# A change to a kernel

A Trainium2 kernel in raw Bass. Each change is traced through the code before it is run; then its result is given, and at the end why.

## The inputs

From the reference program:

~~~python
kernel_name = 'mk_flamingo_gated_d2_seqx_r4_c77a97'
~~~

The reference program's inputs, by name, type and shape:

~~~text
x: float32 [8, 256, 1024]
ctx_4096: float32 [8, 256, 1024]
g_xattn: float32 [2]
g_ffn: float32 [2]
L0_xattn_wq: float32 [1024, 1024]
L0_xattn_wk: float32 [256, 1024]
L0_xattn_wv: float32 [256, 1024]
L0_xattn_wo: float32 [1024, 1024]
L0_xattn_ln_w: float32 [1024]
L0_ffn_W_base: float32 [1024, 1024]
L0_ffn_b_base: float32 [1024]
L0_ffn_enc0: float32 [32, 1024]
L0_ffn_enc1: float32 [8, 1024]
L0_ffn_coefs0: float32 [3, 1024, 32]
L0_ffn_coefs1: float32 [3, 1024, 8]
L0_ffn_mask0: bool [3, 1024, 32]
L0_ffn_mask1: bool [3, 1024, 8]
L1_xattn_Wq: float32 [256, 256]
L1_xattn_bq: float32 [256]
L1_xattn_Wk: float32 [256, 256]
L1_xattn_bk: float32 [256]
L1_xattn_Wv: float32 [256, 256]
L1_xattn_bv: float32 [256]
L1_xattn_proj_k: float32 [1024, 64]
L1_xattn_proj_v: float32 [1024, 64]
L1_xattn_Wm: float32 [256, 256]
L1_xattn_bm: float32 [256]
L1_ffn_weight: float32 [1024, 1024]
~~~

## The kernel

This version passes the check below. Parts that the changes do not touch are left out, as marked.

~~~python
from contextlib import ExitStack
import numpy as np
import concourse.bass as bass
from concourse import mybir
F32 = mybir.dt.float32
F32R = mybir.dt.float32r
BF16 = mybir.dt.bfloat16
U8 = mybir.dt.uint8
U32 = mybir.dt.uint32
ALU = mybir.AluOpType
ACT = mybir.ActivationFunctionType
AX_X = mybir.AxisListType.X
ABSMAX = bass.bass_isa.ReduceOp.absmax
P = 128
B, S, D = 8, 256, 1024
TT = S // P
KT = D // P
# ... lines 18 to 26 left out
R0, R1, NE = 32, 8, 3
RR = R0 + R1
# ... lines 29 to 38 left out
def hold(engine, sh):
    engine.sem_inc(sh.held, 1)
# ... lines 41 to 45 left out
        def sb(name, shape, dt=F32):
            return es.enter_context(nc.sbuf_tensor("z_" + name, shape, dt))
# ... lines 48 to 50 left out
        self.scale = sb("scale", [P, 2])
# ... lines 52 to 54 left out
        self.rstd = sb("rstd", [P, B, TT])
# ... lines 56 to 60 left out
        self.sb = sb
    def scale_of(self, nc, dve, m, done):
        dve.wait_ge(self.all_done, done)
        at = 3 * (done - 1)
# ... lines 65 to 87 left out
def setup_stage(nc, ctx, g_xattn, g_ffn):
    sh = Shared()
    sh.ident = ctx.enter_context(nc.sbuf_tensor("ident", [P, P], F32))
    sh.gates = ctx.enter_context(nc.sbuf_tensor("gates", [P, 4], F32))
    sh.gate_raw = ctx.enter_context(nc.sbuf_tensor("gate_raw", [P, 4], F32))
    sh.minus_half = ctx.enter_context(nc.sbuf_tensor("minus_half", [P, 4], F32))
    sh.ident_done = ctx.enter_context(nc.semaphore("ident_done"))
    sh.held = ctx.enter_context(nc.semaphore("held"))
    sh.gates_loaded = ctx.enter_context(nc.semaphore("gates_loaded"))
# ... lines 97 to 113 left out
        self.hi, self.lo = self.both[:, 0], self.both[:, 1]
class Rows:
    def __init__(self, nc, es):
        self.batches = es.enter_context(nc.sbuf_tensor("rows", [P, 2, TT, D], F32))
        self.blocks = [self.batches[:, u, t, :] for u in range(2) for t in range(TT)]
        self.wo_loaded = [es.enter_context(nc.semaphore(f"rows_wo_loaded{n}")) for n in range(4)]
        self.wo_high = es.enter_context(nc.semaphore("rows_wo_high"))
        self.wo_split = es.enter_context(nc.semaphore("rows_wo_split"))
        self.o_loaded = es.enter_context(nc.semaphore("rows_o_loaded"))
def context_stage(nc, sh, c, scratch, wq, first_x, first_norm):
    SLOTS, GROUP = 4, B // 2
# ... lines 125 to 132 left out
    with ExitStack() as es:
        sems = []
        es.callback(lambda: free_semaphores(nc, sems))
        def sb(name, shape, dt=F32):
            return es.enter_context(nc.sbuf_tensor("c_" + name, shape, dt))
        def sem(name):
            sems.append(nc.alloc_semaphore("c_" + name))
            return sems[-1]
        raw = sb("raw", [P, SLOTS, D])
# ... lines 142 to 238 left out
        def _(pe):
# ... lines 240 to 244 left out
            def key_parts(b):
# ... lines 246 to 248 left out
                for kt in range(KT):
                    if kt % QK == 0:
                        pe.wait_ge(raw_lo, ctx_chunk(b, kt // QK) + 1)
                    for half in range(HALF0):
                        cols = slice(half * P, (half + 1) * P)
# ... lines 254 to 257 left out
            def value_parts(b, t):
                u, rows = b % 2, slice(t * P, (t + 1) * P)
# ... lines 260 to 316 left out
        def _(dve):
# ... lines 318 to 327 left out
            def low_wq(kt):
                n = wq_chunk(kt)
                dve.wait_ge(raw_hi, n + 1)
                nc.vector.scalar_tensor_tensor(wq.lo[:, kt, :], raw[:, n % SLOTS, :], ln_w[:, kt:kt + 1], plain(wq.hi)[:, kt, :],
                                               op0=ALU.mult, op1=ALU.subtract).then_inc(raw_lo, 1)
            def low_keys(b):
                for half in range(HALF0):
                    dve.wait_ge(k_high, HALF0 * b + half + 1)
# ... lines 336 to 344 left out
            def finish_v1(b):
# ... lines 346 to 348 left out
                for odd in range(2):
                    lo, hi = odd * NK1, (odd + 1) * NK1
# ... lines 351 to 372 left out
            for b in range(B):
# ... lines 374 to 388 left out
                else:
                    dve.wait_ge(colsum_full, 1)
                    nc.vector.tensor_copy(colsum[0:1, :], psM[0:1, 0:NK1]).then_inc(colsum_copied, 1)
                    nc.vector.tensor_copy(colsum_v[0:1, :, :], psM[0:1, NK1:MID].unsqueeze(1).broadcast_to([1, 2, NK1])
# ... lines 393 to 401 stand in the diff
                    first_norm.moments_of(dve, u, first_x[:, u])
                mid(b, 0)
# ... lines 404 to 407 left out
        def _(act):
            def high_weight(n, part, hi):
                kts = slice(QK * part, QK * (part + 1))
                act.wait_ge(raw_loaded[n % SLOTS], 16 * (n // SLOTS + 1))
                nc.scalar.copy(hi[:, kts, 0:KV0], raw[:, n % SLOTS, :].rearrange("p (k o) -> p k o", k=QK)).then_inc(raw_hi, 1)
            def high_ctx(b, part):
                n, u, kts = ctx_chunk(b, part), b % 2, slice(QK * part, QK * (part + 1))
# ... lines 415 to 417 left out
                nc.scalar.copy(cT_hi[:, u, kts, :].rearrange("p k s -> p (k s)"), raw[:, n % SLOTS, :]).then_inc(raw_hi, 1)
            def high_wq(kt):
                n = wq_chunk(kt)
                act.wait_ge(raw_loaded[n % SLOTS], 16 * (n // SLOTS + 1))
                nc.scalar.mul(wq.hi[:, kt, :], raw[:, n % SLOTS, :], ln_w[:, kt:kt + 1]).then_inc(raw_hi, 1)
            def high_keys(b):
                if b >= 2:
                    act.wait_ge(out_stored[b % 2], 64 * (b // 2))
                for half in range(HALF0):
                    act.wait_ge(psK_full, HALF0 * b + half + 1)
                    nc.scalar.mul(k0_hi[:, b % 2, half, :], psK[:, half, 0:S], HD0 ** -0.5).then_inc(k_high, 1)
# ... lines 429 to 449 left out
class Norm:
    def __init__(self, nc, es, name, sh):
        def sb(n, shape):
            return es.enter_context(nc.sbuf_tensor(f"{name}_{n}", shape, F32))
        def sem(n):
            return es.enter_context(nc.semaphore(f"{name}_{n}"))
        self.nc, self.sh = nc, sh
        self.stats = sb("stats", [P, TT, 2, 6])
        self.moments = sb("moments", [P, TT, 2])
        self.tmp = sb("tmp", [P, 4, TT])
        self.rstd = sb("rstd", [P, TT])
        self.stats_done = sem("stats_done")
        self.moments_done = sem("moments_done")
        self.rstd_steps = sem("rstd_steps")
        self.normed = sem("normed")
    def stats_of(self, x, t):
        for h in range(2):
            last = self.nc.vector.bn_stats(self.stats[:, t, h, :], x[:, t, h * HALF_N:(h + 1) * HALF_N])
        return last
    def moments_of(self, dve, b, x, last_tile_only=False):
        nc = self.nc
        for t in range(TT - 1 if last_tile_only else 0, TT):
            last = self.stats_of(x, t)
        last.then_inc(self.stats_done, 1)
        self.aggregate(dve, b)
# ... lines 475 to 481 left out
    STEPS, STEPS_RMS = 2, 6
    def rstd_of(self, pool, b, rms):
        nc, tmp = self.nc, self.tmp
        steps = self.STEPS_RMS if rms else self.STEPS
        var, half = self.moments[:, :, 1], self.sh.minus_half[:, 0:TT]
        done = [0]
        def step(instruction):
            instruction.then_inc(self.rstd_steps, 1)
            done[0] += 1
            pool.wait_ge(self.rstd_steps, steps * b + done[0])
        pool.wait_ge(self.moments_done, b + 1)
# ... lines 493 to 502 left out
        nc.gpsimd.tensor_tensor(tmp[:, 3, :], tmp[:, 2, :], tmp[:, 0, :], ALU.mult).then_inc(self.rstd_mid, 1)
        pool.wait_ge(self.rstd_mid, b + 1)
        step(nc.gpsimd.tensor_tensor(self.rstd[:, :], tmp[:, 3, :], half, ALU.pow))
    def normalise(self, dve, b, x, out, steps):
        dve.wait_ge(self.rstd_steps, steps * b + steps)
        for t in range(TT):
            last = self.nc.vector.tensor_scalar(out[:, t, :], x[:, t, :], self.moments[:, t, 0:1],
                                                self.rstd[:, t:t + 1], ALU.subtract, ALU.mult)
        last.then_inc(self.normed, 1)
class StreamNorm(Norm):
    def __init__(self, nc, es, name, sh):
        super().__init__(nc, es, name, sh)
        self.mean = es.enter_context(nc.sbuf_tensor(f"{name}_mean", [P, B, TT], F32))
        self.var = es.enter_context(nc.sbuf_tensor(f"{name}_var", [P, B, TT], F32))
        self.rstds = es.enter_context(nc.sbuf_tensor(f"{name}_rstds", [P, B, TT], F32))
# ... lines 518 to 520 left out
    def keep(self, dve, b):
        nc, at = self.nc, bass.ds(b, 1)
        dve.wait_ge(self.moments_done, b + 1)
        hold(dve, self.sh)
        nc.vector.tensor_copy(self.mean[:, at, :].rearrange("p b t -> p (b t)"), self.moments[:, :, 0])
        nc.vector.tensor_copy(self.var[:, at, :].rearrange("p b t -> p (b t)"), self.moments[:, :, 1]).then_inc(self.kept, 1)
    def rstd_of_batch(self, pool, b):
        nc, rstd = self.nc, self.rstds[:, bass.ds(b, 1), :].rearrange("p b t -> p (b t)")
        pool.wait_ge(self.kept, b + 1)
        hold(pool, self.sh)
        nc.gpsimd.tensor_tensor(self.tmp[:, 0, :], self.var[:, bass.ds(b, 1), :].rearrange("p b t -> p (b t)"),
                                self.eps[:, :], ALU.add).then_inc(self.rstd_steps, 1)
        pool.wait_ge(self.rstd_steps, 2 * b + 1)
        nc.gpsimd.tensor_tensor(rstd, self.tmp[:, 0, :], self.sh.minus_half[:, 0:TT], ALU.pow).then_inc(self.rstd_steps, 1)
    def normalise_tile(self, b, t, x, out):
        at = bass.ds(b, 1)
        self.nc.vector.tensor_scalar(out[:, t, :], x[:, t, :], self.mean[:, at, t], self.rstds[:, at, t],
                                     ALU.subtract, ALU.mult).then_inc(self.normed, 1)
def plain(tile):
    return tile.bitcast(F32)
def attn0_stage(nc, sh, c, scratch, wq, rows, norm):
# ... lines 542 to 563 stand in the diff
        k_stack = sb("k_stack", [P, 2, NKV0, S], F32R)
        v0 = sb("v0", [P, 2, TT, KV0])
# ... lines 566 to 569 left out
        recip_head = sb("recip_head", [P, 2, TT, JH0])
        recip = sb("recip", [P, 2, TT, JH0, HD0])
# ... lines 572 to 591 stand in the diff
        scores_full, max_ready, exp_done = sem("scores_full"), sem("max_ready"), sem("exp_done")
        psT_full = [sem(f"psT_full{p}") for p in range(2)]
# ... lines 594 to 598 left out
        coefs_loaded = sem("coefs_loaded")
# ... lines 600 to 604 left out
        def _(sp):
            for h in range(2):
# ... lines 607 to 614 stand in the diff
                                 scratch[name][bass.ds(b, 1)].rearrange("b (g c) s -> c (b g) s", c=HD0)
# ... lines 616 to 623 stand in the diff
                        sp.dma_start(plain(q_stack)[part * HD0:(part + 1) * HD0, tiles, j, :],
                                     plain(src)[j * HD0:(j + 1) * HD0, tiles, :]).then_inc(q_stacked[h], 16)
            def store_quad(b, h):
                sp.wait_ge(o_ready, KT * b + QUAD * (h + 1) + 1)
# ... lines 628 to 641 stand in the diff
                    sp.dma_start(table(quarter, part), rows_of_table[part, :, :, quarter * QUARTER:(quarter + 1) * QUARTER]
                                 ).then_inc(table_loaded[quarter % 2], 16)
# ... lines 644 to 650 stand in the diff
                    sp.wait_ge(o_stored[h], 17)
                sp.dma_start(rows.batches[:, 0].rearrange("p t (k s) -> p (t k) s", s=S),
                             scratch["o"][0].rearrange("(k p) s -> p k s", p=P)).then_inc(rows.o_loaded, 16)
            def body(i, final):
                for u in range(2):
                    b = 2 * i + u
# ... lines 657 to 663 stand in the diff
                        for quarter in range(2, 4):
                            load_wo(2 * quarter)
                            load_wo(2 * quarter + 1)
# ... lines 667 to 676 stand in the diff
                        sp.wait_ge(o_ready, KT * b + 1)
# ... lines 678 to 684 stand in the diff
            with sp.Fori(0, PAIRS - 1) as i:
# ... lines 686 to 688 left out
            sp.dma_start(scratch["update"], update[:, :]).then_inc(update_stored, 16)
# ... lines 690 to 693 left out
        def _(pool):
            def spread_reciprocals(b, t):
                pool.wait_ge(head_ready, KT * b + t + 1)
# ... lines 697 to 756 stand in the diff
                    pe.wait_ge(q_stacked[t // QUAD], 16 * QUAD_DMAS * (b + 1) + 1)
                if n == 0:
                    pe.wait_ge(kv_loaded[u], 16 * 5 * (i + 1))
                for j in range(JH0):
                    last = nc.tensor.matmul(psS[:, 2 * (n % 2) + j // 2, (j % 2) * S:(j % 2 + 1) * S],
# ... lines 762 to 771 left out
            def values(b, u, t):
# ... lines 773 to 783 left out
                for s in range(TT):
                    last = nc.tensor.transpose(psO[:, 1, s * P:(s + 1) * P],
# ... lines 786 to 802 stand in the diff
                last = nc.tensor.matmul(psQ[0:RR, 0:QUARTER], wsum[:, kt, :], table(quarter, kt // QUAD)[:, kt % QUAD, :],
# ... lines 804 to 808 left out
            def body(i, final):
                for u in range(2):
                    b = 2 * i + u
                    more = not (final and u == 1)
                    for n in range(UNITS):
                        pe.wait_ge(exp_done, UNITS * b + n + 1)
                        if n + 2 < UNITS:
                            scores(b, i, u, n + 2)
# ... lines 817 to 822 stand in the diff
                            query_step(b + 1, 1 - u, n)
                        else:
                            for quarter, kt in update_steps.get(n, ()):
                                update_part(quarter, kt)
                    values(b, u, KT - 1)
# ... lines 828 to 831 left out
        def _(dve):
# ... lines 833 to 853 stand in the diff
                nc.vector.tensor_reduce(negmax[:, n % 2, :], psS[:, bank:bank + 2, :].rearrange("p a (j k) -> p (a j) k", k=S),
# ... lines 855 to 861 stand in the diff
                    dve.wait_ge(o_stored[t // QUAD], 16 * b + 1)
                dve.wait_ge(psO_full, KT * b + t + 1)
# ... lines 864 to 873 stand in the diff
                dve.wait_ge(masked_done, 1)
                nc.vector.tensor_tensor(wsum[:, :, :], coefs[:, 0, :, :], coefs[:, 1, :, :], ALU.add).then_inc(masked_done, 1)
                dve.wait_ge(masked_done, 2)
                nc.vector.tensor_tensor(wsum[:, :, :], wsum[:, :, :], coefs[:, 2, :, :], ALU.add).then_inc(summed, 1)
            def copy_update(quarter):
                dve.wait_ge(update_full, quarter + 1)
                nc.vector.tensor_scalar(update[:, quarter * QUARTER:(quarter + 1) * QUARTER], psQ[0:RR, 0:QUARTER], 0.5, None, ALU.mult
                                        ).then_inc(update_copied, 1)
            def body(i, final):
                for u in range(2):
# ... lines 884 to 893 stand in the diff
                                                  psT[:, 0, :].rearrange("p (j q) -> p j q", j=JH0)).then_inc(psT_copied[0], 1)
# ... lines 895 to 898 left out
                        if n + 2 < UNITS:
# ... lines 900 to 920 stand in the diff
                        low_of_wo(KT - 1)
# ... lines 922 to 925 left out
        def _(act):
            act.sem_inc(psT_copied[1], 1)
            def exponentials(b, n):
                act.wait_ge(max_ready, UNITS * b + n + 1)
                t, qb = n // TT, n % TT
                for j in range(JH0):
                    last = nc.scalar.activation(prob[:, n % 2, j, :],
                                                psS[:, 2 * (n % 2) + j // 2, (j % 2) * S:(j % 2 + 1) * S], ACT.Exp,
# ... lines 934 to 937 left out
            def body(i, final):
                for u in range(2):
                    b = 2 * i + u
                    more = not (final and u == 1)
# ... lines 942 to 955 left out
def mid_stage(nc, sh, c, scratch, quant, w_out, w_ffn, rows, stream, x2_norm, attn1_bias):
    ident = sh.ident
    STEPS, STACK = 2 * B, 3 * RR
    with ExitStack() as es:
        sems = []
        es.callback(lambda: free_semaphores(nc, sems))
        def sb(name, shape, dt=F32):
            return es.enter_context(nc.sbuf_tensor("m_" + name, shape, dt))
        def sem(name):
            sems.append(nc.alloc_semaphore("m_" + name))
            return sems[-1]
# ... lines 967 to 969 left out
        at = -(-nc.sbuf_base // 32) * 32
# ... lines 971 to 983 left out
        norm = Norm(nc, es, "m_norm", sh)
# ... lines 985 to 1079 left out
        def _(pool):
            nc.gpsimd.memset(x2_norm.eps[:, :], LN_EPS).then_inc(x2_norm.eps_filled, 1)
            pool.wait_ge(x2_norm.eps_filled, 1)
            for kt in range(KT):
                for h in range(2):
                    cols = slice(h * HALF_N, (h + 1) * HALF_N)
# ... lines 1086 to 1109 left out
        def _(pe):
            def products(s, t, h):
                u, w = s % 2, (w_out if s < B else w_ffn)
                rows_t, cols = slice(t * P, (t + 1) * P), slice(h * HALF_N, (h + 1) * HALF_N)
# ... lines 1114 to 1159 left out
        def _(dve):
            def low_of_o(s):
                src = rows.batches[:, 0].rearrange("p t (k s) -> p (t k) s", s=S) if s == 0 else plain(a_lo)[:, s % 2]
                for n in range(4):
                    cols = slice(2 * n, 2 * n + 2)
# ... lines 1165 to 1167 left out
            def low_of_x(f):
                s = B + f
                for n in range(4):
                    cols = slice(2 * n, 2 * n + 2)
# ... lines 1172 to 1175 left out
            def evict(s, t, h):
                cols = slice(h * HALF_N, (h + 1) * HALF_N)
# ... lines 1178 to 1184 left out
            def moments(f):
# ... lines 1186 to 1188 left out
            def normalise(f):
                if f == 0:
                    dve.wait_ge(x1_stored[0], 16 * (B // 2))
                else:
                    dve.wait_ge(psT_full, 4 * f)
                norm.normalise(dve, f, first_rows(f), xn, norm.STEPS)
# ... lines 1195 to 1329 left out
        self.wq = es.enter_context(nc.sbuf_tensor("attn1_wq", [P, CT1, S], F32, side="right"))
# ... lines 1331 to 1335 left out
    ident = sh.ident
# ... lines 1337 to 1347 left out
        def sb(name, shape, dt=F32):
            return es.enter_context(nc.sbuf_tensor("b_" + name, shape, dt))
        def sem(name):
            return es.enter_context(nc.semaphore("b_" + name))
        wmT = sb("wmT", [P, CT1, S])
        bq, bm, wqT = bias.q, bias.out, bias.wq
        mask = sb("mask", [P, HT1, NK1])
# ... lines 1355 to 1360 left out
        q_hi = sb("q_hi", [P, TILES, HALF_N], F32R)
        q_lo = sb("q_lo", [P, TILES, HALF_N], F32R)
# ... lines 1363 to 1379 left out
        psS = es.enter_context(nc.psum_tensor("b_psS", [P, BANKS, HALF_N], F32))
        psQ = es.enter_context(nc.psum_tensor("b_psQ", [P, HALF_N], F32))
# ... lines 1382 to 1392 left out
        q_stacked = [sem(f"q_stacked{h}") for h in range(2)]
# ... lines 1394 to 1518 left out
            def query(a, k, dt):
                t, h = tile_of(k)
                if dt == 0:
                    pe.wait_ge(x2_norm.normed, 4 * a + 2 * h + 2)
                if dt == 0 and a:
                    done = [output_of(*step)[0] for step in STEPS[:STEPS.index((a - 1, k)) + 1]]
                    if sum(map(real, done)):
                        pe.wait_ge(y_ready, sum(map(real, done)))
                    else:
                        pe.wait_ge(q_ready, TILES * a + k)
                last = nc.tensor.matmul(query_bank(a, k), wqT[:, dt, t * P:(t + 1) * P], xn[:, dt, h * HALF_N:(h + 1) * HALF_N],
                                        start=(dt == 0), stop=(dt == CT1 - 1))
                if dt == CT1 - 1:
                    last.then_inc(query_full, 1)
# ... lines 1533 to 1870 left out
def ffn1_stage(nc, sh, scratch, out, quant, x):
    TILES, Y_SLOTS, AHEAD = B * TT, 4, 3
    with ExitStack() as es:
        def sb(name, shape, dt=F32):
            return es.enter_context(nc.sbuf_tensor("q_" + name, shape, dt))
        def sem(name):
            return es.enter_context(nc.semaphore("q_" + name))
# ... lines 1878 to 1881 left out
        offset = sb("offset", [P, 2, B, TT])
# ... lines 1883 to 1902 left out
        def rows_of(k, cols=slice(0, D)):
# ... lines 1904 to 2007 left out
        def _(act):
            act.wait_ge(factors_ready, 4)
            def scale(k):
                b, t = k // TT, k % TT
                if k >= AHEAD:
                    act.wait_ge(total_ready, k - AHEAD + 1)
                for m, dst, ready in ((1, shifted, shifted_ready), (0, scaled, scaled_ready)):
                    nc.scalar.activation(dst[:, k % AHEAD, :], rows_of(k), ACT.Identity, bias=offset[:, m, b, t:t + 1],
                                         scale=factor[:, m, b, t:t + 1]).then_inc(ready, 1)
# ... lines 2017 to 2042 left out
def build(nc, a, out):
    scratch = {}
    for name in ("k0_hi", "k0_lo"):
        scratch[name] = nc.dram_tensor("scratch_" + name, [B, KV0, S], F32).ap()
    scratch["update"] = nc.dram_tensor("scratch_update", [RR, D], F32).ap()
    scratch["o"] = nc.dram_tensor("scratch_o", [B, D, S], F32).ap()
    for name, width in (("v0", TT * KV0), ("k1", CT1 * NK1), ("v1", S)):
        scratch[name] = nc.dram_tensor("scratch_" + name, [B, P, width], F32).ap()
    scratch["x1"] = nc.dram_tensor("scratch_x1", [B, S, D], F32).ap()
    scratch["weight"] = nc.dram_tensor("scratch_weight", [KT, P, D], BF16).ap()
    with ExitStack() as es:
        sh = setup_stage(nc, es, a["g_xattn"], a["g_ffn"])
# ... lines 2055 to 2057 left out
        at = -(-nc.sbuf_base // 32) * 32
        wide = SplitWeight(nc, es, "wide")
        stream = nc.alloc_sbuf_tensor_at("stream", [P, B, TT, D], F32, offset=at)
        with ExitStack() as early:
            rows = Rows(nc, early)
            with ExitStack() as first:
                norm = Norm(nc, first, "norm0", sh)
                norm.rstd_mid = first.enter_context(nc.semaphore("norm0_rstd_mid"))
# ... lines 2066 to 2073 left out
def inverse_rfft_table():
# ... lines 2075 to 2077 left out
    table[D - 1] = np.where(o % 2 == 0, 1.0, -1.0) * D ** -0.5
    k = np.arange(1, D // 2)[:, None]
    angle = 2.0 * np.pi * ((k * o) % D) / D
    table[1:D - 1:2] = (2.0 / D) ** 0.5 * np.cos(angle)
    table[2:D:2][:D // 2 - 1] = (2.0 / D) ** 0.5 * np.sin(angle)
    return table.astype(np.float32)
_LAID_OUT = ("ctx", "wk", "wv", "wq", "ln_w", "proj_k", "proj_v", "Wk1", "Wv1", "bk1", "bv1",
             "wo", "W_base", "enc0", "enc1", "bq1", "bm1", "Wq1", "Wm1")
def transposed_tiles(w):
    rows, columns = w.shape
    return w.T.reshape(columns // P, P, rows).transpose(1, 0, 2)
def halves(tiles):
# ... lines 2090 to 2095 stand in the diff
    lay["wqT"] = transposed_tiles(by_tile).transpose(1, 0, 2)
    lay["ln_col"] = a["ln_w"].reshape(KT, P).T
    lay["projs"] = np.concatenate([a["proj_k"], a["proj_v"]], axis=1).reshape(KT, P, 2 * NK1).transpose(1, 0, 2)
    by_head = [a[name].reshape(HD1, NH1, S).transpose(1, 0, 2).reshape(S, S) for name in ("Wk1", "Wv1")]
    lay["w1T"] = np.stack([transposed_tiles(w) for w in by_head], axis=1)
    lay["woT"] = a["wo"].reshape(D, HALF0, JH0, REP0, HD0).transpose(1, 3, 2, 4, 0).reshape(KT, P, D)
    lay["W_baseT"] = a["W_base"].T.reshape(KT, P, D)
    lay["enc"] = np.concatenate([a["enc0"], a["enc1"]], axis=0)
    lay["wq1T"] = transposed_tiles(a["Wq1"].reshape(HD1, NH1, S).transpose(1, 0, 2).reshape(S, S))
    lay["wm1T"] = transposed_tiles(a["Wm1"].reshape(S, HD1, NH1).transpose(0, 2, 1).reshape(S, S))
    lay.update(attn1_tables())
    lay["bq_col"] = a["bq1"].reshape(HD1, CT1, HT1).transpose(2, 0, 1).reshape(P, CT1)
# ... lines 2108 to 2110 left out
def attn1_tables():
# ... lines 2112 to 2114 left out
    lay = {"head_mask": np.broadcast_to(block[:, :, None], (P, HT1, NK1))}
    rows = (row[:, None] // HD1 % 2 == np.arange(2)) * HD1 ** -0.5
# ... lines 2117 to 2119 left out
    part, tile = np.arange(2), np.arange(CT1)
# ... lines 2121 to 2146 left out
~~~

## The check

Each version is built for the chip and then run in the instruction-level simulator with its race detector on. The run must end, and the outputs must be finite and agree with the reference within bounds. A version can fail by a data race, a semaphore race, a deadlock, NaN or inf, wrong values, a read of memory that it has not written, or a refusal by the build. The simulator fills memory that was never written with NaN and refuses most reads of bytes that still belong to an earlier tile.

## Change 1, to the kernel above

~~~diff
--- before.py
+++ after.py
@@ -393,9 +393,8 @@
                                           ).then_inc(colsum_copied, 1)
                 if b == GROUP:
                     finish_k1(0)
-                if b in (GROUP + 1, GROUP + 2):
-                    u = b - GROUP - 1
-                    first_norm.normalise(dve, u, first_x[:, u], first_x[:, u], first_norm.STEPS_RMS)
+                if b == GROUP + 1:
+                    first_norm.normalise(dve, 0, first_x[:, 0], first_x[:, 0], first_norm.STEPS_RMS)
                 if b in (GROUP, GROUP + 1):
                     u = b - GROUP
                     dve.wait_ge(x_loaded[u], 16)
@@ -542,22 +541,33 @@
     ident = sh.ident
     UNITS = KT * TT
     XFILLS = KT // 2
-    Q_USES = XFILLS + KT
     QUAD = KT // 2
     BANK0_DVE = set(range(XFILLS + 1, UNITS, 2))
     QUAD_DMAS = JH0 * 4
     PROBS = TT + 1
-    COPY_STEP = {f + 1: f for f in range(XFILLS)}
-    for t in range(KT - 1):
-        COPY_STEP[XFILLS + 1 + 3 * (t // 2) + 2 * (t % 2)] = XFILLS + t
+    USES, WIDE_TILE = KT + 1, QUAD + 1
+    WIDE_UNIT, FIRST_WIDE = TT * WIDE_TILE, XFILLS + WIDE_TILE
+    FIRST_USES = XFILLS + USES
+    PIECES = KT // 2
+    def uses_before(b):
+        return FIRST_USES + USES * b
+    def query_use(t):
+        return t if t < WIDE_TILE else t + 1
+    def kts_of(piece):
+        return slice(2 * piece, 2 * piece + 2)
     with ExitStack() as es:
         def sb(name, shape, dt=F32):
             return es.enter_context(nc.sbuf_tensor("a_" + name, shape, dt))
         def sem(name):
             return es.enter_context(nc.semaphore("a_" + name))
-        x = rows.batches
-        xT_hi = sb("xT_hi", [P, KT, S], F32R)
-        xT_lo = sb("xT_lo", [P, KT, S], F32R)
+        x = rows.batches[:, 0]
+        at = -(-nc.sbuf_base // 32) * 32
+        xT_hi = sb("xT_hi", [P, 2, KT, S], F32R)
+        xT_lo = sb("xT_lo", [P, 2, KT, S], F32R)
+        free_hi = nc.alloc_sbuf_tensor_at("a_free_hi", [P, 2, KT, S], F32, offset=at)
+        xT_raw = nc.alloc_sbuf_tensor_at("a_xT_raw", [P, 2, KT, S], F32, offset=at + 2 * KT * S * 4)
+        wide = sb("wide", [P, 2, TT, P])
+        per_token = wide.rearrange("p m t q -> p m (t q)")
         q_hi = sb("q_hi", [P, KT, S], F32R)
         q_lo = sb("q_lo", [P, KT, S], F32R)
         q_stack = sb("q_stack", [P, KT, JH0, S], F32R)
@@ -572,20 +582,27 @@
         def probs_of(n):
             return PROBS - 1 if n % TT else n // TT % (PROBS - 1)
         recipT = sb("recipT", [P, S])
-        oT = sb("oT", [P, KT, S])
+        oT = rows.batches[:, 1].rearrange("p t (k s) -> p (t k) s", s=S)
         psS = es.enter_context(nc.psum_tensor("a_psS", [P, 4, HALF_N], F32))
         psT = es.enter_context(nc.psum_tensor("a_psT", [P, 2, HALF_N], F32))
         psO = es.enter_context(nc.psum_tensor("a_psO", [P, 2, S], F32))
         psQ = es.enter_context(nc.psum_tensor("a_psQ", [P, HALF_N], F32))
-        coefs = sb("coefs", [P, NE, KT, RR])
-        masks = sb("masks", [P, NE, KT, RR], U8)
-        wsum = sb("wsum", [P, KT, RR])
-        update = sb("update", [RR, D])
+        wo_blocks = rows.blocks[0:2] + [free_hi[:, 0, QUAD * h:QUAD * (h + 1), :].rearrange("p k s -> p (k s)")
+                                        for h in range(2)]
+        free_lo = xT_raw[:, 0].rearrange("p k s -> p (k s)")
+        update = free_lo[0:RR, 0:D]
+        masks = free_lo[:, 0:NE * KT * RR // 4].bitcast(U8).rearrange("p (e k r) -> p e k r", e=NE, k=KT)
+        coefs = free_lo[:, D:D + NE * KT * RR].rearrange("p (e k r) -> p e k r", e=NE, k=KT)
+        wsum = coefs[:, 0]
         QUARTER, UPDATE_STEP = D // 4, UNITS - 3 * 4
         def table(quarter, part):
             return plain((q_hi, q_lo)[part])[:, quarter % 2 * QUAD:(quarter % 2 + 1) * QUAD, :]
         x_loaded = [sem(f"x_loaded{u}") for u in range(2)]
         kv_loaded = [sem(f"kv_loaded{u}") for u in range(2)]
+        xT_loaded = [sem(f"xT_loaded{u}") for u in range(2)]
+        xT_centred, xT_scaled = sem("xT_centred"), sem("xT_scaled")
+        xT_high, xT_split = sem("xT_high"), sem("xT_split")
+        wide_ready = sem("wide_ready")
         psQ_full, psQ_hi = sem("psQ_full"), sem("psQ_hi")
         psQ_lo = sem("psQ_lo")
         q_stacked = [sem(f"q_stacked{h}") for h in range(2)]
@@ -607,8 +624,11 @@
                 sp.sem_inc(q_stacked[h], 1)
                 sp.sem_inc(o_stored[h], 1)
             def load_x(b, u):
-                sp.dma_start(x[:, u, :, :], c["x"][bass.ds(b, 1)].rearrange("b (t p) d -> p (b t) d", p=P)
+                sp.dma_start(x[:, :, :], c["x"][bass.ds(b, 1)].rearrange("b (t p) d -> p (b t) d", p=P)
                              ).then_inc(x_loaded[u], 16)
+            def load_xT(b, u):
+                sp.dma_start(xT_raw[:, u].rearrange("p k s -> p (k s)"),
+                             c["xT"][bass.ds(b, 1)].rearrange("b p n -> p (b n)")).then_inc(xT_loaded[u], 16)
             def load_kv(b, u):
                 for part, name in enumerate(("k0_hi", "k0_lo", "k0_hi", "k0_lo")):
                     sp.dma_start(plain(k_stack)[part * HD0:(part + 1) * HD0, u, :, :],
@@ -616,8 +636,8 @@
                                  ).then_inc(kv_loaded[u], 16)
                 sp.dma_start(v0[:, u].rearrange("p a n -> p (a n)"),
                              scratch["v0"][bass.ds(b, 1)].rearrange("b p n -> p (b n)")).then_inc(kv_loaded[u], 16)
-            def stack_quad(b, h):
-                sp.wait_ge(psQ_lo, Q_USES * b + XFILLS + QUAD * (h + 1) + 1)
+            def stack_quad(b, h, uses):
+                sp.wait_ge(psQ_lo, uses + 1)
                 tiles = slice(QUAD * h, QUAD * (h + 1))
                 for part, src in enumerate((q_hi, q_hi, q_lo, q_lo)):
                     for j in range(JH0):
@@ -628,14 +648,16 @@
                 o_rows = scratch["o"].rearrange("b (h t p) s -> b h p t s", h=HALF0, p=P)
                 sp.dma_start(o_rows[bass.ds(b, 1), h].rearrange("b p t s -> p (b t) s"),
                              oT[:, QUAD * h:QUAD * (h + 1), :]).then_inc(o_stored[h], 16)
+            load_xT(1, 1)
             load_kv(0, 0)
-            stack_quad(0, 0)
-            for name, lo, ranks in (("0", 0, R0), ("1", R0, R1)):
-                for e in range(NE):
-                    sp.dma_start(coefs[:, e, :, lo:lo + ranks],
-                                 c["coefs" + name][e].rearrange("(t p) r -> p t r", p=P)).then_inc(coefs_loaded, 16)
-                    sp.dma_start(masks[:, e, :, lo:lo + ranks],
-                                 c["mask" + name][e].rearrange("(t p) r -> p t r", p=P)).then_inc(coefs_loaded, 16)
+            stack_quad(0, 0, XFILLS + QUAD)
+            def load_coefs():
+                for name, lo, ranks in (("0", 0, R0), ("1", R0, R1)):
+                    for e in range(NE):
+                        sp.dma_start(coefs[:, e, :, lo:lo + ranks],
+                                     c["coefs" + name][e].rearrange("(t p) r -> p t r", p=P)).then_inc(coefs_loaded, 16)
+                        sp.dma_start(masks[:, e, :, lo:lo + ranks],
+                                     c["mask" + name][e].rearrange("(t p) r -> p t r", p=P)).then_inc(coefs_loaded, 16)
             def load_table(quarter):
                 rows_of_table = c["irfft"].rearrange("(h t p) o -> h p t o", h=2, p=P)
                 for part in range(2):
@@ -644,7 +666,7 @@
             def load_wo(n):
                 if n >= 4:
                     sp.wait_ge(rows.wo_split, n - 3)
-                sp.dma_start(rows.blocks[n % 4], c["woT"][n]).then_inc(rows.wo_loaded[n % 4], 16)
+                sp.dma_start(wo_blocks[n % 4], c["woT"][n]).then_inc(rows.wo_loaded[n % 4], 16)
             def load_first_o():
                 sp.wait_ge(rows.wo_split, KT - 2)
                 for h in range(2):
@@ -657,7 +679,7 @@
                     if final and u == 1:
                         sp.wait_ge(q_stacked[0], 16 * QUAD_DMAS * B + 1)
                         load_table(0)
-                    stack_quad(b, 1)
+                    stack_quad(b, 1, uses_before(b) - (1 if final and u == 1 else 0))
                     if final and u == 1:
                         sp.wait_ge(q_stacked[1], 16 * QUAD_DMAS * B + 1)
                         load_table(1)
@@ -667,10 +689,13 @@
                             sp.wait_ge(update_full, quarter - 1)
                             load_table(quarter)
                     if not final:
-                        sp.wait_ge(psQ_full, Q_USES * b + XFILLS)
+                        sp.wait_ge(psQ_full, uses_before(b))
                         load_x(b + 2, u)
+                        load_xT(b + 2, u)
                     elif u == 0:
-                        sp.wait_ge(psQ_full, Q_USES * (B - 1) + XFILLS)
+                        sp.wait_ge(norm.moments_done, B)
+                        sp.wait_ge(psQ_full, uses_before(b))
+                        load_coefs()
                         for n in range(4):
                             load_wo(n)
                     if not (final and u == 1):
@@ -678,7 +703,7 @@
                         load_kv(b + 1, 1 - u)
                     store_quad(b, 0)
                     if not (final and u == 1):
-                        stack_quad(b + 1, 0)
+                        stack_quad(b + 1, 0, uses_before(b) + QUAD)
                     else:
                         load_first_o()
                     store_quad(b, 1)
@@ -697,60 +722,72 @@
                 hold(pool, sh)
                 nc.gpsimd.tensor_copy(recip[:, t % 2], recip_head[:, t % 2].unsqueeze(3).broadcast_to([P, TT, JH0, HD0])
                                       ).then_inc(recip_ready, 1)
+            def widen(b):
+                hold(pool, sh)
+                nc.gpsimd.tensor_copy(wide[:, 0], norm.moments[:, :, 0:1].broadcast_to([P, TT, P])).then_inc(wide_ready, 1)
+                nc.gpsimd.tensor_copy(wide[:, 1], norm.rstd[:, :].unsqueeze(2).broadcast_to([P, TT, P])
+                                      ).then_inc(wide_ready, 1)
+            def split_xT(b, u, piece):
+                at = kts_of(piece)
+                pool.wait_ge(xT_scaled, PIECES * (b - 1) + piece + 1)
+                hold(pool, sh)
+                nc.gpsimd.tensor_copy(xT_hi[:, u, at, :], xT_raw[:, u, at, :]).then_inc(xT_high, 1)
+                pool.wait_ge(xT_high, PIECES * (b - 1) + piece + 1)
+                nc.gpsimd.tensor_tensor(xT_lo[:, u, at, :], xT_raw[:, u, at, :], plain(xT_hi)[:, u, at, :], ALU.subtract
+                                        ).then_inc(xT_split, 1)
+            widen(1)
+            for piece in range(PIECES):
+                split_xT(1, 1, piece)
             def body(i, final):
                 for u in range(2):
                     b = 2 * i + u
                     for t in range(KT):
                         spread_reciprocals(b, t)
-                        if t == 5 and not final:
+                        if t == 3 and not final:
                             norm.rstd_of(pool, b + 2, rms=True)
+                            pool.wait_ge(psQ_full, uses_before(b) - USES + QUAD + 2)
+                            widen(b + 2)
+                        if t >= 5 and not final:
+                            for piece in {5: (0,), 6: (1, 2), 7: (3,)}[t]:
+                                split_xT(b + 2, u, piece)
                         if final and u == 1:
-                            pool.wait_ge(psQ_full, Q_USES * B)
+                            pool.wait_ge(psQ_full, uses_before(B - 1) - 1)
                             pool.wait_ge(rows.wo_loaded[t % 4], 16 * (t // 4 + 1))
-                            nc.gpsimd.tensor_copy(wq.hi[:, t, :], rows.blocks[t % 4]).then_inc(rows.wo_high, 1)
+                            nc.gpsimd.tensor_copy(wq.hi[:, t, :], wo_blocks[t % 4]).then_inc(rows.wo_high, 1)
             with pool.Fori(0, PAIRS - 1) as i:
                 body(i, False)
             body(PAIRS - 1, True)
         @block.tensor
         def _(pe):
-            def bank_of(use, prologue):
-                return psS[:, use % 4, :] if prologue and use < Q_USES - 1 else psQ[:, :]
-            def transposed_x(b, u, f, prologue=False):
-                bank = bank_of(f, prologue)
-                if f == 0 and not prologue:
-                    pe.wait_ge(norm.normed, b + 1)
-                if not prologue:
-                    pe.wait_ge(psQ_lo, Q_USES * b + f + 1)
+            def transposed_first(f):
                 for q in range(2):
                     for t in range(TT):
                         kt = 2 * f + q
-                        last = nc.tensor.transpose(bank[:, (q * TT + t) * P:(q * TT + t + 1) * P],
-                                                   x[:, u, t, kt * P:(kt + 1) * P], ident[:, :])
+                        last = nc.tensor.transpose(psS[:, f, (q * TT + t) * P:(q * TT + t + 1) * P],
+                                                   x[:, t, kt * P:(kt + 1) * P], ident[:, :])
                 last.then_inc(psQ_full, 1)
-            def query(b, t, tiles, prologue=False):
-                use = XFILLS + t
-                bank = bank_of(use, prologue)
-                if not prologue:
-                    if tiles[0] == 0:
-                        pe.wait_ge(psQ_lo, Q_USES * b + use + 1)
-                elif use < Q_USES - 1:
-                    pe.wait_ge(psQ_lo, XFILLS + 1 if t == 0 else use - 2)
+            def turned_wide(b):
+                pe.wait_ge(wide_ready, 2 * b)
+                for m in range(2):
+                    for t in range(TT):
+                        at = (m * TT + t) * P
+                        last = nc.tensor.transpose(psQ[:, at:at + P], wide[:, m, t, :], ident[:, :])
+                last.then_inc(psQ_full, 1)
+            def query(bank, u, t, tiles):
                 for kt in tiles:
                     for w, a in ((wq.hi, xT_hi), (wq.lo, xT_hi), (wq.hi, xT_lo)):
-                        last = nc.tensor.matmul(bank[:, 0:S], w[:, kt, t * P:(t + 1) * P], a[:, kt, :],
+                        last = nc.tensor.matmul(bank[:, 0:S], w[:, kt, t * P:(t + 1) * P], a[:, u, kt, :],
                                                 start=(kt == 0 and w is wq.hi and a is xT_hi),
                                                 stop=(kt == KT - 1 and a is xT_lo))
                 if tiles[-1] == KT - 1:
                     last.then_inc(psQ_full, 1)
             def query_step(b, u, n):
-                if n < XFILLS:
-                    transposed_x(b, u, n)
-                    return
-                three, part = (n - XFILLS) // 3, (n - XFILLS) % 3
-                if part == 0:
-                    query(b, 2 * three, range(KT))
-                else:
-                    query(b, 2 * three + 1, range((part - 1) * KT // 2, part * KT // 2))
+                t, half = n // 2, n % 2
+                if half == 0:
+                    pe.wait_ge(psQ_lo, uses_before(b - 1) + query_use(t) + 1)
+                if t == 0:
+                    pe.wait_ge(xT_split, PIECES * (b - 1) + (half + 1) * PIECES // 2)
+                query(psQ, u, t, range(half * KT // 2, (half + 1) * KT // 2))
             def scores(b, i, u, n):
                 t, qb = n // TT, n % TT
                 if n % (UNITS // 2) == 0:
@@ -786,17 +823,28 @@
                                                recip[:, t % 2, s, :, :].rearrange("p j c -> p (j c)"), ident[:, :])
                 last.then_inc(psO_full, 1)
             for f in range(XFILLS):
-                transposed_x(0, 0, f, True)
+                transposed_first(f)
             for t in range(KT):
-                query(0, t, range(KT), True)
-            pe.wait_ge(psQ_lo, Q_USES)
+                use = XFILLS + query_use(t)
+                if t == 0:
+                    pe.wait_ge(psQ_lo, XFILLS + 1)
+                elif t < WIDE_TILE:
+                    pe.wait_ge(psQ_lo, use - 2)
+                elif t < KT - 1:
+                    if t == WIDE_TILE:
+                        turned_wide(1)
+                    pe.wait_ge(psQ_lo, use - 3)
+                else:
+                    pe.wait_ge(psQ_lo, FIRST_WIDE + 2)
+                query(psS[:, t % 4, :] if t < KT - 1 else psQ, 0, t, range(KT))
+            pe.wait_ge(psQ_lo, FIRST_USES)
             scores(0, 0, 0, 0)
             scores(0, 0, 0, 1)
             def update_part(quarter, kt):
                 if kt == 0:
                     if quarter == 0:
                         pe.wait_ge(summed, 1)
-                        pe.wait_ge(psQ_lo, Q_USES * B + 1)
+                        pe.wait_ge(psQ_lo, uses_before(B - 1))
                     else:
                         pe.wait_ge(update_copied, quarter)
                     pe.wait_ge(table_loaded[quarter % 2], 32 * (quarter // 2) + 32)
@@ -817,6 +865,9 @@
                         elif more:
                             scores(b + 1, i + u, 1 - u, n + 2 - UNITS)
                         transposes(b, n)
+                        if n == WIDE_UNIT and not final:
+                            pe.wait_ge(psQ_lo, uses_before(b) + WIDE_TILE + 1)
+                            turned_wide(b + 2)
                         if n and n % TT == 0:
                             values(b, u, n // TT - 1)
                         if more:
@@ -833,21 +884,32 @@
             dve.sem_inc(psT_copied[0], 1)
             dve.sem_inc(psQ_lo, 1)
             dve.sem_inc(o_ready, 1)
-            def split(b, use, prologue=False):
-                bank = psS[:, use % 4, :] if prologue else psQ[:, :]
-                dve.wait_ge(psQ_full, Q_USES * b + use + 1)
-                if use < XFILLS:
-                    cols = slice(2 * use, 2 * use + 2)
-                    hi, lo, src = xT_hi[:, cols, :], xT_lo[:, cols, :], bank.rearrange("p (k n) -> p k n", k=2)
-                    high = plain(xT_hi)[:, cols, :]
-                else:
-                    t = use - XFILLS
-                    if t % QUAD == 0:
-                        dve.wait_ge(q_stacked[t // QUAD], 16 * QUAD_DMAS * b + 1)
-                    hi, lo, src, high = q_hi[:, t, :], q_lo[:, t, :], bank[:, 0:S], plain(q_hi)[:, t, :]
+            def halve(use, split, hi, lo, src, high):
+                dve.wait_ge(psQ_full, use + 1)
                 nc.vector.tensor_copy(hi, src).then_inc(psQ_hi, 1)
-                dve.wait_ge(psQ_hi, Q_USES * b + use + 1)
+                dve.wait_ge(psQ_hi, split + 1)
                 nc.vector.tensor_tensor(lo, src, high, ALU.subtract).then_inc(psQ_lo, 1)
+            def split_first(f):
+                at = kts_of(f)
+                halve(f, f, xT_hi[:, 0, at, :], xT_lo[:, 0, at, :], psS[:, f, :].rearrange("p (k n) -> p k n", k=2),
+                      plain(xT_hi)[:, 0, at, :])
+            def split_query(b, t, bank, use):
+                if t % QUAD == 0:
+                    dve.wait_ge(q_stacked[t // QUAD], 16 * QUAD_DMAS * b + 1)
+                halve(use, XFILLS + KT * b + t, q_hi[:, t, :], q_lo[:, t, :], bank[:, 0:S], plain(q_hi)[:, t, :])
+            def copy_wide(b, use):
+                dve.wait_ge(psQ_full, use + 1)
+                nc.vector.tensor_copy(per_token[:, :, :], psQ[:, :].rearrange("p (m s) -> p m s", m=2)).then_inc(psQ_lo, 1)
+                dve.wait_ge(psQ_lo, use + 2)
+            def centre(b, u, piece):
+                raw = xT_raw[:, u, kts_of(piece), :]
+                nc.vector.tensor_tensor(raw, raw, per_token[:, 0:1, :].broadcast_to([P, 2, S]), ALU.subtract
+                                        ).then_inc(xT_centred, 1)
+            def scale(b, u, piece):
+                raw = xT_raw[:, u, kts_of(piece), :]
+                dve.wait_ge(xT_centred, PIECES * (b - 1) + piece + 1)
+                nc.vector.tensor_tensor(raw, raw, per_token[:, 1:2, :].broadcast_to([P, 2, S]), ALU.mult
+                                        ).then_inc(xT_scaled, 1)
             def maximum(b, n):
                 dve.wait_ge(scores_full, UNITS * b + n + 1)
                 bank = 2 * (n % 2)
@@ -855,7 +917,7 @@
                                         AX_X, ALU.max, negate=True).then_inc(max_ready, 1)
             def low_of_wo(n):
                 dve.wait_ge(rows.wo_high, n + 1)
-                nc.vector.tensor_tensor(wq.lo[:, n, :], rows.blocks[n % 4], plain(wq.hi)[:, n, :], ALU.subtract
+                nc.vector.tensor_tensor(wq.lo[:, n, :], wo_blocks[n % 4], plain(wq.hi)[:, n, :], ALU.subtract
                                         ).then_inc(rows.wo_split, 1)
             def normalise_o(b, t):
                 if t % QUAD == 0:
@@ -864,10 +926,23 @@
                 nc.vector.tensor_copy(recipT[:, :], psO[:, 1, :]).then_inc(recipT_ready, 1)
                 dve.wait_ge(recipT_ready, KT * b + t + 1)
                 nc.vector.tensor_tensor(oT[:, t, :], psO[:, 0, :], recipT[:, :], ALU.mult).then_inc(o_ready, 1)
-            for use in range(Q_USES - 1):
-                split(0, use, True)
+            for f in range(XFILLS):
+                split_first(f)
+            for t in range(KT - 1):
+                if t == WIDE_TILE:
+                    copy_wide(1, FIRST_WIDE)
+                    dve.wait_ge(xT_loaded[1], 16)
+                    centre(1, 1, 0)
+                split_query(0, t, psS[:, t % 4, :], XFILLS + query_use(t))
+                if t >= WIDE_TILE:
+                    scale(1, 1, t - WIDE_TILE)
+                    centre(1, 1, t - WIDE_TILE + 1)
             maximum(0, 0)
             maximum(0, 1)
+            split_query(0, KT - 1, psQ, FIRST_USES - 1)
+            scale(1, 1, PIECES - 2)
+            centre(1, 1, PIECES - 1)
+            scale(1, 1, PIECES - 1)
             def masked_sum():
                 dve.wait_ge(coefs_loaded, 16 * 4 * NE)
                 nc.vector.tensor_tensor(coefs[:, :, :, :], coefs[:, :, :, :], masks[:, :, :, :], ALU.mult).then_inc(masked_done, 1)
@@ -884,10 +959,8 @@
                     b = 2 * i + u
                     more = not (final and u == 1)
                     for n in range(UNITS):
-                        if n == 0:
-                            split(b, Q_USES - 1)
-                        elif n in COPY_STEP and more:
-                            split(b + 1, COPY_STEP[n])
+                        if n and n % TT == 0 and more:
+                            split_query(b + 1, n // TT - 1, psQ, uses_before(b) + query_use(n // TT - 1))
                         if n in BANK0_DVE:
                             dve.wait_ge(psT_full[0], UNITS * b + n + 1)
                             nc.vector.tensor_copy(probT[:, probs_of(n), 0, :, :],
@@ -900,21 +973,32 @@
                             maximum(b, n + 2)
                         elif more:
                             maximum(b + 1, n + 2 - UNITS)
+                        if n == WIDE_UNIT and not final:
+                            copy_wide(b + 2, uses_before(b) + WIDE_TILE)
                         if n and n % 2 == 0:
                             normalise_o(b, n // 2 - 1)
                             if not more:
                                 low_of_wo(n // 2 - 1)
-                        if n == 6 and final and u == 0:
+                        if n == 12 and final and u == 0:
                             masked_sum()
                         if n == 6 and not final:
+                            dve.wait_ge(norm.rstd_steps, norm.STEPS_RMS * (b + 2))
                             dve.wait_ge(x_loaded[u], 16 * i + 16)
-                            norm.stats_of(x[:, u], 0)
-                        if n == 9 and not final:
-                            norm.moments_of(dve, b + 2, x[:, u], last_tile_only=True)
-                        if n == 12 and not final:
-                            norm.normalise(dve, b + 2, x[:, u], x[:, u], norm.STEPS_RMS)
+                            norm.stats_of(x, 0)
+                        if n == 7 and not final:
+                            norm.moments_of(dve, b + 2, x, last_tile_only=True)
+                        if n > WIDE_UNIT and not final:
+                            piece = n - WIDE_UNIT - 1
+                            if piece == 0:
+                                dve.wait_ge(xT_loaded[u], 16 * i + (16 if u == 0 else 32))
+                            else:
+                                scale(b + 2, u, piece - 1)
+                            if piece < PIECES:
+                                centre(b + 2, u, piece)
                         if n > UPDATE_STEP and (n - UPDATE_STEP) % 3 == 0 and not more:
                             copy_update((n - UPDATE_STEP) // 3 - 1)
+                    if more:
+                        split_query(b + 1, KT - 1, psQ, uses_before(b) + query_use(KT - 1) - (1 if final else 0))
                     normalise_o(b, KT - 1)
                     if not more:
                         copy_update(3)
@@ -2090,6 +2174,7 @@
     return tiles.reshape(P, 2, KT // 2 * tiles.shape[2]).transpose(1, 0, 2)
 def layouts(inputs):
     lay, a = {}, {short: np.asarray(inputs[name]) for short, name in _NAMES.items()}
+    lay["xT"] = np.stack([transposed_tiles(a["x"][b]).reshape(P, KT * S) for b in range(B)])
     lay["ctxT"] = np.stack([halves(transposed_tiles(a["ctx"][b])) for b in range(B)])
     lay["wkT"], lay["wvT"] = halves(transposed_tiles(a["wk"])), halves(transposed_tiles(a["wv"]))
     by_tile = a["wq"].reshape(HALF0, JH0, REP0, HD0, D).transpose(0, 2, 1, 3, 4).reshape(D, D)
~~~

### Trace

1. Hunks in order.
- Context stage: only batch 0 is normalised; batch 1 stays raw.
- Attn0 head: new constants. x is one slot (`rows.batches[:, 0]`). xT_hi and xT_lo have two slots. `a_free_hi` and `a_xT_raw` are placed at fixed offsets. `wide` is new.
- oT moves to `rows.batches[:, 1]`; update, masks and coefs move onto xT_raw slot 0; wo_blocks uses x and free_hi; new semaphores are added.
- SP: load_xT, load_coefs, and new psQ_lo/psQ_full wait values.
- Pool: widen and split_xT.
- PE: transposed_first, turned_wide, query, query_step, prologue waits, update_part.
- DVE: halve, split_query, copy_wide, centre, scale, and new places in the body.
- Layouts: `lay["xT"]`.

2. Constants: UNITS=16, XFILLS=4, USES=9, WIDE_TILE=5, WIDE_UNIT=10, FIRST_WIDE=9, FIRST_USES=13, PIECES=4. `uses_before(b)` = 13+9b. `query_use(t)` is 0..4 for t=0..4 and 6,7,8 for t=5,6,7. Use 5 is the wide transpose.

3. Aliases. xT_hi takes 2\*8\*256\*4 = 16384 bytes from `at`. `a_xT_raw` is at `at + 2 * KT * S * 4`, hence exactly over xT_lo; free_hi lies over xT_hi. Does the raw load of batch 2 overwrite xT_lo slot 0 while batch 0 reads it? SP waits psQ_full >= 13, and the 13 uses of the prologue include every query of batch 0. For b the wait is `uses_before(b)`, which includes t=7 of batch b. The same value protects xT_hi slot u, because the pool's split follows the load through xT_scaled. Ordered. The in-place subtraction into xT_lo reads and writes the same elements.

4. Space inside the free slot: masks take 960/4=240 words from 0, and coefs take words 1024..1983 of 2048. update covers words 0..1023 on 40 partitions, written after summed has followed the mask read. coefs load in b=6 after psQ_full >= 67, when batch 6's queries have read slot 0. No overlap in time.

5. Prologue banks. transposed_first uses psS banks 0..3. Query t=0 waits psQ_lo >= 5, which is the initial 1 plus four splits. t=4 returns to bank 0 with use 8 and waits 6: t=0 has been split. t=5 (use 10) waits 7, so t=1 is split; t=6 (use 11) waits 8, so t=2 is split. t=7 uses psQ and waits FIRST_WIDE+2 = 11: four fills, five queries, one wide copy, plus 1. DVE provides exactly that. The prologue ends with psQ_full=13 and psQ_lo=14. `pe.wait_ge(psQ_lo, FIRST_USES)` = 13 leaves only the t=7 split on psQ open, so scores may use psS.

6. Wide and normalisation path. widen(1) gives wide_ready=2, and turned_wide(1) waits 2. In body b=0 the pool waits psQ_full >= 13-9+4+2 = 10, which is the earlier wide transpose at use 9, before refilling `wide`. DVE runs moments at n=7, the pool does rstd at t=3, PE transposes at n=10, and DVE copies at n=10. centre runs at n=11..14 and scale at n=12..15. The pool splits piece 0 at t=5, pieces 1,2 at t=6, piece 3 at t=7. Is there a circle between normalise_o and these splits? At n=12 normalise_o(5) needs the reciprocal of t=5, issued before split piece 0; scale(0) follows it on DVE. t=6 and t=7 have the same order on the pool. No circle. The operands of gpsimd are all in SBUF, so PSUM is not touched by it.

7. Reload of x: load_x(3) at b=1 waits psQ_full >= 22. That is t=7 of batch 1, which needed the t=6 split at DVE n=14, well after the moments at n=7 of b=0. xT_loaded[1] counts 16 in the prologue, then `16*i+32`; slot 0 uses `16*i+16`. These agree.

8. Count for body b=0. Query t=0 waits 13+0+1=14, present. t=4 waits 18, reached by four splits. The wide waits 13+5+1=19, reached by five. t=5 waits `uses_before(0)+query_use(5)+1` = 20, reached only with the wide copy. DVE's split of t=5 uses 13+6=19 and waits psQ_full >= 20: 13+5+1+1. t=7 waits 22 on psQ_lo. Body end: psQ_full=22, psQ_lo=23, one more than `uses_before(1)`. Middle trip b=3: start 40 and 41; t=5 waits 47 = 41+5+1. Agrees.

9. Last trips. The Fori covers i=0..2, so b=0..5, each with nine uses: at the start of b=6 psQ_full=67 and psQ_lo=68. Body(3, True) has final=True. At u=0, `more = not (final and u == 1)` is True, so query_step(7, 1, n) runs. The wide is issued only under `if n == WIDE_UNIT and not final`, and copy_wide likewise. Batch 7's wide was already made in b=5, so b=6 has eight uses.
Queries t=0..4 bring psQ_full to 72 and psQ_lo to 73 after their splits. At n=10 PE executes `pe.wait_ge(psQ_lo, uses_before(b - 1) + query_use(t) + 1)` with b=7, t=5: 67+6+1 = 74. Only 73 is there.

10. Can DVE supply the missing increment? Its next split, at n=12, is split_query(7, 5, psQ, 67+6), and halve waits psQ_full >= 74. PE has produced 72 and stands before query t=5. Even after t=5 the count would be 73. Before n=12 DVE has only maxima, copies, reciprocals and normalise_o, which do not touch psQ_lo. So PE waits for 74 for ever and DVE stops for lack of PE's work.

11. Could an increment in left-out lines balance it? The passing code used Q_USES=12 per batch, a wait of `Q_USES * B + 1` = 97 in update_part, and one initial increment: exactly one per split. The new code's other final waits agree with 75 uses: `uses_before(B - 1) - 1` = 75 on the pool, `uses_before(B-1)` = 76 on psQ_lo in update_part, and `- (1 if final else 0)` in the last split_query. That correction covers t=7 only; t=5 and t=6 on DVE, and t=5,6,7 on PE, lack it.

12. Remaining places: stack_quad(7, 1, 75) waits 76, consistent with 75 splits but never reached. wo_blocks loads wait for psQ_full 67 and moments_done 8, so x and free_hi slot 0 are free.

13. Weighing: no earlier race, unwritten read or illegal operand turned up. The stall at b=6, n=10 holds on every schedule: PE needs psQ_lo 74 where 73 is the most that can arrive. The forecast is a hang in the last pair of batches.

Verdict before the run: it deadlocks (chance of passing: 4 in 100).

### Result

The version deadlocked.

~~~text
DeadlockException: Deadlock detected!
simulate(): machine quiescent with 64 timeline(s) still parked — deadlock:
  core 0 I-1744: parked on SemWait { wait: SyncWait { sync_type: semaphore, id: 153, ant_name: Some("a_o_ready"), wait_mode: sem_ge_imm, wait_value: Some(57), wait_reg: None }, receive_overhead_ns: 0 }
  core 0 I-2075: parked on SemWait { wait: SyncWait { sync_type: semaphore, id: 149, ant_name: Some("a_head_ready"), wait_mode: sem_ge_imm, wait_value: Some(54), wait_reg: None }, receive_overhead_ns: 8 }
  core 0 I-4222: parked on SemWait { wait: SyncWait { sync_type: semaphore, id: 139, ant_name: Some("a_psQ_lo"), wait_mode: sem_ge_imm, wait_value: Some(74), wait_reg: None }, receive_overhead_ns: 29 }
~~~

## Trying a fix

Steps 9 to 11 found this: I-4222's `a_psQ_lo` 74 is batch 7's t=5 query, while only 73 can arrive. PE's t=5 to 7 and DVE's t=5 and 6 must drop the missing wide use; the t=7 split already does, as do the later totals.

~~~diff
--- before.py
+++ after.py
@@ -552,6 +552,6 @@
     def uses_before(b):
         return FIRST_USES + USES * b
-    def query_use(t):
-        return t if t < WIDE_TILE else t + 1
+    def query_use(t, turned=True):
+        return t + 1 if turned and t >= WIDE_TILE else t
     def kts_of(piece):
         return slice(2 * piece, 2 * piece + 2)
@@ -782,8 +782,8 @@
                 if tiles[-1] == KT - 1:
                     last.then_inc(psQ_full, 1)
-            def query_step(b, u, n):
+            def query_step(b, u, n, turned):
                 t, half = n // 2, n % 2
                 if half == 0:
-                    pe.wait_ge(psQ_lo, uses_before(b - 1) + query_use(t) + 1)
+                    pe.wait_ge(psQ_lo, uses_before(b - 1) + query_use(t, turned) + 1)
                 if t == 0:
                     pe.wait_ge(xT_split, PIECES * (b - 1) + (half + 1) * PIECES // 2)
@@ -872,5 +872,5 @@
                             values(b, u, n // TT - 1)
                         if more:
-                            query_step(b + 1, 1 - u, n)
+                            query_step(b + 1, 1 - u, n, not final)
                         else:
                             for quarter, kt in update_steps.get(n, ()):
@@ -961,5 +961,5 @@
                     for n in range(UNITS):
                         if n and n % TT == 0 and more:
-                            split_query(b + 1, n // TT - 1, psQ, uses_before(b) + query_use(n // TT - 1))
+                            split_query(b + 1, n // TT - 1, psQ, uses_before(b) + query_use(n // TT - 1, not final))
                         if n in BANK0_DVE:
                             dve.wait_ge(psT_full[0], UNITS * b + n + 1)
~~~

In b=6, PE now waits for psQ_lo 73, 74 and 75 before t=5, 6 and 7, and DVE waits for psQ_full 73 and 74 before splits 5 and 6. Each count is met by the step before it. The batch ends at 75 and 76, as the later waits expect. Earlier batches keep their counts. The remaining risk is a fault in the reused buffers of the last batch, which the hang hid; the printed waits order them. Chance of passing: 85 in 100.

The patched version passed the check.

The pass confirms the recounted waits: the last pair of batches now ends, with correct values and no race reported, in the simulator only. The patch cures the fault. It changes wait values alone, adds no order and gives up no part of the change. The t=7 split keeps its own `- (1 if final else 0)`; passing `not final` there would state the skipped use in one way. The PE and DVE hunks were not run apart.

## Why change 1 failed

The deciding rule comes from the code: a wait on a running counter can be met only if the increments up to its value are issued without that wait having to pass first. Before the change, each batch made `Q_USES` uses in the last pair too, so one formula fitted all trips. A chip would hang too; the Trainium skill's page "Debugging Trainium Hangs" lists unsatisfiable semaphore waits as a cause. Not run there.

The trace in hindsight. The forecast of a deadlock was right. Step 9 decided it, with the semaphore and value that the message prints. Step 10, that DVE cannot supply the missing increment, and step 11, that the correction already in the change reached only t=7 on DVE, also hold. Step 3's "exactly over xT_lo" rests on the allocator placing the `sb` tensors from `at` back to back, which no printed line shows. The pass of the patched version shows no fault from aliasing, prologue banks or split order, in the simulator only; the deadlocked run never reached the trip of the last batch.

To carry over. When a step that increments running counters is skipped in some trip, recompute every later wait on those counters, on each engine, in that trip and in the trips after it; one corrected wait does not show that its neighbours were corrected.
